# A change to a kernel

A Trainium2 kernel in raw Bass. Each change is traced through the code before it is run; then its result is given, and at the end why.

## The inputs

The reference program's inputs, by name, type and shape:

~~~text
x: float32 [16, 128, 128]
ctx_1024: float32 [16, 128, 128]
L0_xattn_Wq: float32 [128, 128]
L0_xattn_bq: float32 [128]
L0_xattn_Wk: float32 [128, 128]
L0_xattn_bk: float32 [128]
L0_xattn_Wv: float32 [128, 128]
L0_xattn_bv: float32 [128]
L0_xattn_Wo: float32 [128, 128]
L0_xattn_bo: float32 [128]
L0_ffn_Wr: float32 [128, 16]
L0_ffn_Wg: float32 [16, 128, 64]
L0_ffn_Wu: float32 [16, 128, 64]
L0_ffn_Wd: float32 [16, 64, 128]
L0_ffn_Sg: float32 [128, 128]
L0_ffn_Su: float32 [128, 128]
L0_ffn_Sd: float32 [128, 128]
~~~

## The kernel

This version passes the check below. Parts that the changes do not touch are left out, as marked.

~~~python
from contextlib import ExitStack
import numpy as np
import concourse.bass as bass
from concourse import mybir
F32 = mybir.dt.float32
F32R = mybir.dt.float32r
F16 = mybir.dt.float16
BF16 = mybir.dt.bfloat16
ALU = mybir.AluOpType
ACT = mybir.ActivationFunctionType
AX_X = mybir.AxisListType.X
P = 128
H, DH = 16, 8
HG = 4
NHG = H // HG
NB = 2
T = NB * P
E, FE = 16, 64
NCH = E * FE // P + 1
SHARED = NCH - 1
PAIRS = SHARED // 2
# ... lines 22 to 30 left out
def at_start(i):
    return isinstance(i, int) and i == 0
# ... lines 33 to 35 left out
def constants():
    i = np.arange(P)
    dist = ((BIAS_A + np.abs(i[:, None] - i[None, :])) / BIAS_SCALE).astype(np.float16)
    feature = np.arange(E * FE).reshape(SHARED, P)
    owner = np.arange(E).reshape(E // 2, 2).T.reshape(E)
    select = (owner[:, None, None] == feature[None] // FE).astype(np.float32)
    return {"c_ident": np.eye(P, dtype=np.float32), "c_dist": dist, "c_select": select}
def xattn_moe_kernel(nc, x, ctxT, wqkvoT, bqk, bv, bo, wgT, wuT, wd, wr, c_ident, c_dist, c_select, out):
    NG = x.shape[1] // NB
# ... lines 45 to 50 left out
    with stack:
# ... lines 52 to 55 left out
        def sem(name):
            return stack.enter_context(nc.semaphore(name))
        x_all = sb("x_all", [P, NG * NB, P])
        x1_all = sb("x1_all", [P, NG * NB, P])
        wT = sb("wT", [P, 4, P])
# ... lines 61 to 69 left out
        select = sb("select", [ER, SHARED, P])
# ... lines 71 to 73 left out
        bias_T = sb("bias_T", [P, 2, HG * P])
        neg_half, eps_sb = sb("neg_half", [P, NB]), sb("eps_sb", [P, NB])
        ctx_all = sb("ctx_all", [P, NG * T])
        ctx_g = sb("ctx_g", [P, T])
        stats1, mv1 = sb("stats1", [P, NB, 6]), sb("mv1", [P, NB, 2])
        ve1, rstd1 = sb("ve1", [P, NB]), sb("rstd1", [P, NB])
        xn, xnT = sb("xn", [P, NB, P]), sb("xnT", [P, T])
        qk_parts = sb("qk_parts", [P, 2, 2, T], F16)
        stacks_sb = sb("stacks_sb", [AROWS, 2, 2, H, T], F16)
# ... lines 83 to 96 left out
        x2_hi, x2_lo = sb("x2_hi", [P, T], F32R), sb("x2_lo", [P, T], F32R)
# ... lines 98 to 103 left out
        cwT = sb("cwT", [E, T])
        select_r, cwT_r = sb("select_r", [ER, SHARED, P], F32R), sb("cwT_r", [ER, T], F32R)
        cwT_hi = sb("cwT_hi", [ER, T], F32R)
        crep = sb("crep", [P, NCH - 1, T])
        th, tg = sb("th", [P, 2, T]), sb("tg", [P, 2, T])
        hid = sb("hid", [P, 2, NCH, T])
        zero, ones16 = sb("zero", [P, 1]), sb("ones16", [P, 1])
        carrier, pool_carrier = sb("carrier", [P, 1]), sb("pool_carrier", [P, 2])
        qk_dram = nc.dram_tensor("qk_dram", [2, 5, P, T], F16, kind="Internal").ap()
        cw_dram = nc.dram_tensor("cw_dram", [NG, E, T], F32, kind="Internal").ap()
        ps_s = [psum("ps_s0", [P, 512]), psum("ps_s1", [P, 512])]
        ps_st = [psum("ps_st0", [P, 512]), psum("ps_st1", [P, 512])]
        ps_pv = psum("ps_pv", [P, 512])
        def scores_bank(a, g):
            return ps_st[g % 2 if at_start(a) else (g + 1) % 2]
        ps_up = [psum("ps_up0", [P, 2, T]), psum("ps_up1", [P, 2, T])]
        ps_m = psum("ps_m", [P, 512])
        ps_nm = ps_pv[0:2 * H, T:T + P // 2].bitcast(F16)
        ps_qk, ps_v, ps_k0 = ps_st[1], ps_s[1][:, 0:T], ps_s[0][:, 0:T]
        ps_x2T, ps_lg, ps_cwT = ps_st[0][:, 0:T], ps_st[0][:, T:T + NB * E], ps_pv[0:E, 0:T]
        ps_xT = ps_st[0][:, T:2 * T]
        ps_bias = (ps_up[0][:].rearrange("p k t -> p (k t)"), ps_m[:])
        ps_dn, ps_aT, ps_o = ps_m[:, 0:T], ps_m[:, T:T + P], ps_m[:, T + P:2 * T]
        ps_spread = [bank[:, i * T:(i + 1) * T] for bank in (ps_s[0], ps_s[1], ps_st[1], ps_st[0]) for i in range(2)]
        s_x, s_wqkvo, s_small, s_ident, s_dist, s_wg, s_wu, s_wd, s_x_rest, s_ctx_rest = (
            sem(n) for n in ("s_x", "s_wqkvo", "s_small", "s_ident", "s_dist", "s_wg", "s_wu", "s_wd", "s_x_rest",
                             "s_ctx_rest"))
        s_ctx, s_qd, s_kd, s_stack, s_cwd, s_out = (sem(n) for n in ("s_ctx", "s_qd", "s_kd", "s_stack", "s_cwd", "s_out"))
        s_crep = [sem("s_crep0"), sem("s_crep1")]
        s_nm = [sem("s_nm0"), sem("s_nm1")]
        wd_half, dve_setup, act_setup = sem("wd_half"), sem("dve_setup"), sem("act_setup")
        xT_mm, q_mm, k_mm, v_mm, s_mm, nm_mm, st_mm, pv_mm, pvT_mm, aT_mm, o_mm, x2T_mm, lg_mm, cwT_mm, up_mm, dn_mm = (
            sem(n) for n in ("xT_mm", "q_mm", "k_mm", "v_mm", "s_mm", "nm_mm", "st_mm", "pv_mm", "pvT_mm", "aT_mm", "o_mm",
                             "x2T_mm", "lg_mm", "cwT_mm", "up_mm", "dn_mm"))
        xT_sb, qkhi_sb, nm_sb, exp_sb, pvev_sb, aT_sb, x2hi_sb, lexp_sb, cwT_sb, tanh_sb = (
            sem(n) for n in ("xT_sb", "qkhi_sb", "nm_sb", "exp_sb", "pvev_sb", "aT_sb", "x2hi_sb", "lexp_sb", "cwT_sb",
                             "tanh_sb"))
        st1_sb, mv1_sb, xn_sb, qklo_sb, v_sb, max_sb, nh_sb, ns_sb, rden_sb, attn_sb, x1_sb, st2_sb, mv2_sb, x2n_sb = (
            sem(n) for n in ("st1_sb", "mv1_sb", "xn_sb", "qklo_sb", "v_sb", "max_sb", "nh_sb", "ns_sb", "rden_sb",
                             "attn_sb", "x1_sb", "st2_sb", "mv2_sb", "x2n_sb"))
        x2lo_sb, lmax_sb, lsh_sb, route_sb, cw_sb, tg_sb, hid_sb, y_sb = (
            sem(n) for n in ("x2lo_sb", "lmax_sb", "lsh_sb", "route_sb", "cw_sb", "tg_sb", "hid_sb", "y_sb"))
        ve1_sb, rstd1_sb, xb_sb, ve2_sb, rstd2_sb, hc_sb, ctx_sb = (
            sem(n) for n in ("ve1_sb", "rstd1_sb", "xb_sb", "ve2_sb", "rstd2_sb", "hc_sb", "ctx_sb"))
        own = sem("pool_own")
# ... lines 149 to 155 stand in the diff
        ROUTE = 6
        def run_steps(eng, step):
            step(0, 1, 2, 3, 1)
            with eng.Fori(0, (NG - 4) // 2) as turn:
                for k in range(1, 3):
                    step(*(turn * 2 + (k + i) for i in range(4)), (k + 1) % 2)
            step(NG - 3, NG - 2, NG - 1, None, (NG - 2) % 2)
            step(NG - 2, NG - 1, None, None, (NG - 1) % 2)
        block = stack.enter_context(nc.Block())
        @block.sync
        def _(sp):
            def write_parts(p, buf):
                if not (at_start(p) or (isinstance(p, int) and p == 1)):
                    sp.wait_ge(st_mm, 2 * NHG * (p - 1))
# ... lines 170 to 176 left out
            def stack_k(p, buf):
                if at_start(p):
                    sp.wait_ge(act_pads, 1)
                elif isinstance(p, int) and p == 1:
                    sp.wait_ge(dve_pads, 2)
                sp.wait_ge(s_kd, 32 * p + 32)
                for plane, row in ((2, 0), (3, 2 * DH)):
                    src = bass.AP(qk_dram.tensor, (buf * 5 + plane) * (P * T), [[H * T, 2 * DH], [1, H * T]])
                    sp.dma_start(stacks_sb[row:row + 2 * DH, buf, 1].rearrange("r h t -> r (h t)"), src).then_inc(s_stack, 16)
            def stack_q(p, buf):
# ... lines 187 to 189 left out
                for row in (0, 2 * DH):
                    src = bass.AP(qk_dram.tensor, buf * 5 * (P * T), [[H * T, 2 * DH], [1, H * T]])
# ... lines 192 to 195 left out
            def spread_weights(f):
# ... lines 197 to 200 left out
                for part in range(2):
                    for odd in range(2):
                        src = bass.AP(cw_dram.tensor, f * (E * T) + (2 * odd + part) * (n * T), [[0, FE], [1, n * T]])
                        sp.dma_start(crep[FE * odd:FE * (odd + 1), n * part:n * part + n].rearrange("e c t -> e (c t)"),
                                     src).then_inc(s_crep[part], 16)
# ... lines 206 to 208 left out
            def load_more():
                sp.wait_ge(s_nm[0], 16)
                sp.wait_ge(s_nm[1], 16)
                sp.dma_start(ctx_all[:, 2 * T:4 * T], ctxT[:, 2 * T:4 * T]).then_inc(s_ctx, 16)
            def load_rest():
                sp.wait_ge(s_stack, 128)
                sp.dma_start(wd_sb[:], wd).then_inc(s_wd, 16)
                sp.dma_start(ctx_all[:, 4 * T:], ctxT[:, 4 * T:]).then_inc(s_ctx_rest, 16)
# ... lines 217 to 220 left out
            def step(f, a, p, q, abuf):
# ... lines 222 to 224 left out
                if p is not None: write_parts(p, 1 - abuf)
                if not at_start(a): shift_rows(a, 0, abuf)
                if p is not None: stack_k(p, 1 - abuf)
                if not at_start(a): shift_rows(a, 1, abuf)
                if p is not None: stack_q(p, 1 - abuf)
                if at_start(a): load_more()
                if f is not None:
                    spread_weights(f)
                if f is not None and not at_start(f):
# ... lines 234 to 236 left out
            sp.dma_start(wT[:], wqkvoT).then_inc(s_wqkvo, 16)
            sp.dma_start(bqk_sb[:], bqk).then_inc(s_wqkvo, 16)
            sp.dma_start(ctx_all[:, 0:2 * T], ctxT[:, 0:2 * T]).then_inc(s_ctx, 16)
# ... lines 240 to 250 left out
            store(NG - 2)
            store(NG - 1)
            sp.wait_ge(s_out, 16 * NG)
        @block.tensor
        def _(pe):
            mm = nc.tensor.matmul
            def keep_clock(n, bank=None):
                for _ in range(n):
                    nc.tensor.transpose(ps_up[1][:, 0, 0:P] if bank is None else bank, ident[:], ident[:])
            def project_x(p):
                pe.wait_ge(xn_sb, p + 1)
                for b in range(NB):
                    last = nc.tensor.transpose(ps_xT[:, b * P:(b + 1) * P], xn[:, b, :], ident[:])
                last.then_inc(xT_mm, 1)
            def project_q(p):
                pe.wait_ge(xT_sb, p + 1)
# ... lines 267 to 273 stand in the diff
                    pe.wait_ge(s_wqkvo, 32)
# ... lines 275 to 281 stand in the diff
                    pe.wait_ge(max_sb, 2 * NHG * p)
                if isinstance(p, int) and p == 2:
                    pe.wait_ge(s_ctx_rest, 16)
                for b in range(NB):
                    last = mm(ps_v[:, b * P:(b + 1) * P], ctx_g[:, b * P:(b + 1) * P], wT[:, 2, :], start=True, stop=True)
                last.then_inc(v_mm, 1)
            def scores(a, b, g, buf):
                bank, n = ps_s[g % 2], 2 * NHG * a + NHG * b + g
                if b == 0 and g == 0:
                    pe.wait_ge(s_stack, 64 * a + 64)
                    if at_start(a):
                        pe.wait_ge(s_dist, 16)
                        pe.wait_ge(act_setup, 1)
                        pe.wait_ge(own, 6)
                        pe.wait_ge(dve_pads, 1)
                        pe.wait_ge(act_pads, 1)
                    elif isinstance(a, int) and a == 1:
# ... lines 299 to 307 stand in the diff
                    last = mm(bank[:, o:o + P], qs[buf][0:ZROWS, h, b * P:(b + 1) * P],
                              ks[buf][0:ZROWS, h, b * P:(b + 1) * P],
                              start=(g > 0), stop=True, skip_group_check=True)
                last.then_inc(s_mm, 1)
            def shift_T(a, b):
                pe.wait_ge(ns_sb, 2 * a + b + 1)
                if b == 1:
                    pe.wait_ge(nm_sb, 2 * a + 1)
                nc.tensor.transpose(ps_nm, nsplit[:, b, :, :].rearrange("p s h -> p (s h)"), ident16[:]).then_inc(nm_mm, 1)
            def bias(bank, g):
                h0, first, last = HG * g, True, None
                n_split = min(max(SPLIT_SLOPES - h0, 0), HG)
                n_small = min(max(SPLIT_SLOPES + SMALL_SLOPES - h0, 0), HG) - n_split
                if n_split:
                    for part in (slope_hi, slope_lo):
                        last = mm(bank[:, 0:n_split * P], dist16[:], part[:, h0:h0 + n_split, :], start=first, stop=False,
                                  skip_group_check=True)
                        first = False
                if n_small:
                    j = h0 + n_split - SPLIT_SLOPES
                    last = mm(bank[:, n_split * P:(n_split + n_small) * P], dist16[:], slope_small[:, j:j + n_small, :],
                              start=first, stop=False, skip_group_check=True)
# ... lines 330 to 337 left out
            def scores_T(a, b, g, buf, f=None):
                bank, n = scores_bank(a, g), 2 * NHG * a + NHG * b + g
                seeded = not at_start(a) and (b, g) in ((0, 0), (1, 0), (1, 1))
                if f is not None:
# ... lines 342 to 344 left out
                if seeded and b == 0:
                    pe.wait_ge(seed0_sb, a)
                elif seeded:
                    pe.wait_ge(seed1_sb, 2 * a + g - 1)
                elif not (at_start(a) and b == 0 and g < 2):
                    pe.wait_ge(exp_sb, n - 1)
# ... lines 351 to 356 left out
                for h in range(HG * g, HG * g + HG):
                    o = (h - HG * g) * P
                    last = mm(bank[:, o:o + P], ks[buf][:, h, b * P:(b + 1) * P], qs[buf][:, h, b * P:(b + 1) * P],
                              start=first, stop=True, skip_group_check=True)
                    first = False
                last.then_inc(st_mm, 1)
            def weigh_values(a, b, f=None):
                pe.wait_ge(exp_sb, 2 * NHG * a + NHG * (b + 1))
# ... lines 365 to 367 left out
                if f is not None:
# ... lines 369 to 371 left out
                for r in range(2):
                    n = (3, 1)[r]
                    for c in range(4):
                        h = 4 * c + 3 * r
                        last = mm(ps_pv[32 * c:32 * c + 32, r * 3 * P:(r * 3 + n) * P], v_aug[:, b, r, c, :],
                                  probs[:, b, h * P:(h + n) * P], start=True, stop=True, skip_group_check=True)
# ... lines 378 to 383 left out
            def attention_T(a, b, f):
                if at_start(a) and b == 0:
                    pe.wait_ge(bias_sb, 2)
# ... lines 387 to 389 left out
                if f is not None and not at_start(f):
                    pe.wait_ge(y_sb, f)
                nc.tensor.transpose(ps_aT, attn[:], ident[:]).then_inc(aT_mm, 1)
            def project_out(a, b):
                pe.wait_ge(aT_sb, 2 * a + b + 1)
                mm(ps_o, attnT[:], wT[:, 3, :], start=True, stop=True).then_inc(o_mm, 1)
# ... lines 396 to 400 left out
            def router(f):
                for b in range(NB):
                    for n, (u, w) in enumerate(((x2_lo, wr_hi), (x2_hi, wr_lo), (x2_hi, wr_hi))):
                        last = mm(ps_lg[:, b * E:(b + 1) * E], u[:, b * P:(b + 1) * P], w[:], start=(n == 0), stop=(n == 2))
                last.then_inc(lg_mm, 1)
            def weights_T(f, a):
                pe.wait_ge(cw_sb, f + 1)
                if a is not None:
# ... lines 409 to 412 left out
            def weights_T_twice(f):
                pe.wait_ge(cw_sb, f + 1)
                for row in (0, 32):
                    for b in range(NB):
                        last = mm(ps_pv[row:row + E, b * P:(b + 1) * P], cw[:, b, :], ident[:], start=True, stop=True,
                                  skip_group_check=True)
                last.then_inc(cwT_mm, 1)
            def up(f, c):
# ... lines 421 to 428 left out
                for k, weights in enumerate(gate_up):
                    for n, w in enumerate(weights):
                        mm(ps_up[c % 2][:, k, :], w[:, c, :], x2_hi[:], start=(k == 0 and n == 0), stop=False,
                           skip_group_check=True)
                if c == 0:
                    pe.wait_ge(x2lo_sb, f + 1)
                for k, (hi, _) in enumerate(gate_up):
                    last = mm(ps_up[c % 2][:, k, :], hi[:, c, :], x2_lo[:], start=False, stop=True, skip_group_check=True)
                last.then_inc(up_mm, 1)
            def down(f, chunks, buf, out_product=None, weighted_sb=None, by_dve=0):
                for c in chunks:
                    if c == 0:
                        if at_start(f):
                            pe.wait_ge(wd_half, 1)
                        elif out_product is None:
                            pe.wait_ge(y_sb, f)
                        if out_product is not None:
                            pe.wait_ge(x1_sb, 2 * out_product + 2)
                    if c == SHARED:
# ... lines 448 to 457 stand in the diff
                    last.then_inc(dn_mm, 1)
            def first():
                scores(0, 0, 0, 0)
                scores(0, 0, 1, 0)
                keep_clock(1)
                project_q(1)
                project_k(1)
# ... lines 465 to 486 left out
                scores_T(0, 1, 2, 0)
                scores_T(0, 1, 3, 0)
                attention_T(0, 0, None)
                weigh_values(0, 1)
                project_out(0, 0)
                project_v(1)
# ... lines 493 to 513 stand in the diff
                scores(a, 1, 1, abuf)
# ... lines 515 to 529 stand in the diff
            def second_half(f, a, p, q, abuf):
                up(f, 4)
                scores_T(a, 0, 2, abuf)
                weights_T(f, a)
                scores_T(a, 0, 3, abuf)
                up(f, 5)
                if not at_start(f): down(f - 1, (8,), abuf)
                scores_T(a, 1, 0, abuf)
                weigh_values(a, 0, f)
                scores_T(a, 1, 1, abuf)
                scores_T(a, 1, 2, abuf)
                values_T(a, 0)
                up(f, 6)
                scores_T(a, 1, 3, abuf)
                attention_T(a, 0, f)
                up(f, 7)
                weigh_values(a, 1)
                project_out(a, 0)
                if p is not None: project_v(p)
                values_T(a, 1)
# ... lines 550 to 556 stand in the diff
            project_x(0)
            keep_clock(3)
            project_q(0)
            keep_clock(5)
            project_v(0)
            keep_clock(5)
            project_x(1)
            keep_clock(24)
            bias_tiles()
            keep_clock(2)
            first()
            run_steps(pe, step)
            f, last = NG - 1, (NG - 1) % 2
            def spread(*chunks):
# ... lines 571 to 590 stand in the diff
            pe.wait_ge(cwT_sb, f + 2)
            pe.wait_ge(cwTlo_sb, 1)
            pe.wait_ge(select_sb, 1)
            spread(0, 1)
            up(f, 6)
            down(f - 1, (8,), 1 - last)
# ... lines 597 to 601 left out
            down(f, range(NCH), last, weighted_sb=hw_sb)
        @block.scalar
        def _(act):
            fn = nc.scalar.activation
            def x_T(p):
                act.wait_ge(xT_mm, p + 1)
                fn(xnT[:], ps_xT, ACT.Copy).then_inc(xT_sb, 1)
            def qk_first():
                act.wait_ge(s_wqkvo, 32)
                act.wait_ge(k_mm, 1)
                fn(qk_parts[:, 1, 0, :], ps_k0, ACT.Identity, bias=bqk_sb[:, 1:2]).then_inc(qkhi_sb, 1)
                x_T(0)
                act.wait_ge(dve_setup, 2)
                act.wait_ge(q_mm, 1)
                fn(qk_parts[:, 0, 0, :], ps_qk[:, 0:T], ACT.Identity, bias=bqk_sb[:, 0:1]).then_inc(qkhi_sb, 1)
            def qk_high(p, k):
                if k:
                    act.wait_ge(k_mm, p + 1)
                    act.wait_ge(s_kd, 32 * p)
                else:
                    act.wait_ge(q_mm, p + 1)
                    act.wait_ge(s_qd, 16 * p)
                fn(qk_parts[:, k, 0, :], ps_qk[:, k * T:(k + 1) * T], ACT.Identity, bias=bqk_sb[:, k:k + 1]).then_inc(qkhi_sb, 1)
            def shift_copy(a, b):
# ... lines 626 to 628 left out
                fn(nmT[:, b, :], ps_nm, ACT.Copy).then_inc(nm_sb, 1)
            def exponential(a, b, g):
                act.wait_ge(st_mm, 2 * NHG * a + NHG * b + g + 1)
                if g == 0 and not at_start(a):
                    act.wait_ge(pv_mm, 2 * a + b - 1)
                fn(probs[:, b, g * HG * P:(g + 1) * HG * P], scores_bank(a, g)[:], ACT.Exp).then_inc(exp_sb, 1)
            def seed_first(a, p):
                if p is not None:
                    act.wait_ge(qklo_sb, 2 * p + 2)
# ... lines 638 to 643 stand in the diff
                    act.wait_ge(pvT_mm, 2 * a + b)
                fn(pv_sb[:], ps_pv[:], ACT.Copy).then_inc(pvev_sb, 1)
            def attention_copy(a, b):
                act.wait_ge(aT_mm, 2 * a + b + 1)
                if not (at_start(a) and b == 0):
                    act.wait_ge(o_mm, 2 * a + b)
                fn(attnT[:], ps_aT, ACT.Copy).then_inc(aT_sb, 1)
            def norm2(a, b):
                act.wait_ge(nmr2_sb, 2 * a + b + 1)
                act.wait_ge(x1_sb, 2 * a + b + 1)
                if not at_start(a):
                    act.wait_ge(x2T_mm, a)
                fn(x2n[:, b, :], x1_all[:, a * NB + b, :], ACT.Identity, bias=nmr2[:, b:b + 1],
                   scale=rstd2[:, b:b + 1]).then_inc(x2n_sb, 1)
            def x2_high(f):
# ... lines 659 to 661 left out
                fn(x2_hi[:], ps_x2T, ACT.Copy).then_inc(x2hi_sb, 1)
            def router_exp(f):
# ... lines 664 to 666 left out
                fn(le[:], lsh[:], ACT.Exp).then_inc(lexp_sb, 1)
            def weights_copy(f):
# ... lines 669 to 671 left out
                fn(cwT[:], ps_cwT, ACT.Copy).then_inc(cwT_sb, 1)
            def tanh(f, c):
# ... lines 674 to 676 left out
                fn(th[:, c % 2, :], ps_up[c % 2][:, 0, :], ACT.Tanh, scale=0.5).then_inc(tanh_sb, 1)
            def up_weights_high():
                act.wait_ge(s_wu, 16)
                fn(wu_hi[:], wu_sb[:], ACT.Copy).then_inc(act_setup, 1)
            def first():
                qk_high(1, 1)
                qk_high(1, 0)
                shift_copy(0, 0)
                up_weights_high()
                shift_copy(0, 1)
                for b in range(NB):
                    for g in range(NHG):
                        exponential(0, b, g)
# ... lines 690 to 705 stand in the diff
                tanh(f, 2)
                seed_first(a, p)
                router_exp(f)
# ... lines 709 to 722 stand in the diff
                exponential(a, 1, 2)
                exponential(a, 1, 3)
                tanh(f, 6)
# ... lines 726 to 735 stand in the diff
            nc.scalar.preload_act_table(ACT.Exp)
            act.wait_ge(zero_sb, 2)
            fill(stacks_sb[:, 0, 1], zero)
            act.wait_ge(act_pads, 1)
            act.wait_ge(dve_pads, 1)
            fill(ks[0][ZROWS:AROWS], ones16)
# ... lines 742 to 746 left out
            for h in range(SPLIT_SLOPES):
                last = fn(slope_hi[:, h, :], ident[:], ACT.Copy, scale=float(m_hi[h]))
            last.then_inc(act_setup, 1)
            x_T(1)
            for h in range(SPLIT_SLOPES):
                fn(slope_lo[:, h, :], ident[:], ACT.Copy, scale=float(m_lo[h]))
            for j in range(SMALL_SLOPES):
                last = fn(slope_small[:, j, :], ident[:], ACT.Copy, scale=float(m[SPLIT_SLOPES + j]))
            last.then_inc(act_setup, 1)
            act.wait_ge(s_wg, 32)
            fn(wg_hi[:], wg_sb[:], ACT.Copy).then_inc(act_setup, 1)
            fn(wr_hi[:], wr_sb[:], ACT.Copy).then_inc(act_setup, 1)
            act.wait_ge(s_stack, 64)
            act.dma_start(wu_sb[:], wuT).then_inc(s_wu, 16)
            act.wait_ge(dve_pads, 2)
            fill(ks[1][ZROWS:AROWS], ones16)
            first()
            run_steps(act, step)
# ... lines 765 to 770 stand in the diff
            router_exp(f)
            tanh(f, 1)
            tanh(f, 2)
            tanh(f, 3)
            tanh(f, 4)
            act.wait_ge(cwT_mm, f + 1)
            act.wait_ge(pool_pads, 2)
            fn(cwT_hi[32:ER], ps_pv[32:ER, 0:T], ACT.Copy).then_inc(cwT_sb, 1)
            fn(cwT_r[0:E], ps_cwT, ACT.Copy).then_inc(cwT_sb, 1)
# ... lines 780 to 782 left out
        def _(dve):
# ... lines 784 to 786 left out
            def norm1_stats(p):
                if at_start(p):
                    dve.wait_ge(s_x, 16)
                elif isinstance(p, int) and p == 2:
                    dve.wait_ge(s_x, 32)
                elif isinstance(p, int) and p == 3:
                    dve.wait_ge(s_x_rest, 16)
                for b in range(NB):
                    v.bn_stats(stats1[:, b, :], x_all[:, p * NB + b, :]).then_inc(st1_sb, 1)
# ... lines 796 to 802 left out
            def norm1(p):
                dve.wait_ge(rstd1_sb, p + 1)
                dve.wait_ge(mv1_sb, NB * p + NB)
                if not at_start(p):
                    dve.wait_ge(xT_mm, p)
                for b in range(NB):
                    last = v.scalar_tensor_tensor(out=xn[:, b, :], in0=x_all[:, p * NB + b, :], scalar=mv1[:, b, 0:1],
                                                  in1=rstd1[:, b:b + 1].to_broadcast([P, P]), op0=ALU.subtract, op1=ALU.mult)
                last.then_inc(xn_sb, 1)
            def qk_low(p, k):
                if at_start(p):
                    dve.wait_ge(qkhi_sb, 2 - k)
                else:
                    dve.wait_ge(qkhi_sb, 2 * p + 2)
                    if k:
                        dve.wait_ge(s_kd, 32 * p)
                    else:
                        dve.wait_ge(s_qd, 16 * p)
                bank = ps_k0 if k and at_start(p) else ps_qk[:, k * T:(k + 1) * T]
                v.scalar_tensor_tensor(out=qk_parts[:, k, 1, :], in0=bank, scalar=bqk_sb[:, k:k + 1],
                                       in1=qk_parts[:, k, 0, :], op0=ALU.add, op1=ALU.subtract).then_inc(qklo_sb, 1)
# ... lines 824 to 834 left out
            def row_max(a, b, g):
                dve.wait_ge(s_mm, 2 * NHG * a + NHG * b + g + 1)
                v.tensor_reduce(nmax[:, b, HG * g:HG * g + HG], ps_s[g % 2][:].rearrange("p (h j) -> p h j", h=HG), AX_X, ALU.max,
                                negate=True).then_inc(max_sb, 1)
            def max_high(a, b):
                dve.wait_ge(max_sb, 2 * NHG * a + NHG * (b + 1))
                v.tensor_copy(nsplit[:, b, 0, :], nmax[:, b, :]).then_inc(nh_sb, 1)
            def max_low(a, b):
                dve.wait_ge(nh_sb, 2 * a + b + 1)
                v.tensor_tensor(nsplit[:, b, 1, :], nmax[:, b, :], nsplit[:, b, 0, :], ALU.subtract).then_inc(ns_sb, 1)
# ... lines 845 to 853 stand in the diff
                v.reciprocal(rden[:], bass.AP(ps_pv, 4 * DH - 1, [list(row), [P - 3, 4], [32, 4]])).then_inc(rden_sb, 1)
            def normalise(a, b):
                row = ps_pv[:].ap[0]
                dve.wait_ge(rden_sb, 2 * a + b + 1)
                if not (at_start(a) and b == 0):
                    dve.wait_ge(aT_mm, 2 * a + b)
# ... lines 860 to 890 left out
            def route(f, i):
                if i == 0:
                    dve.wait_ge(lexp_sb, f + 1)
                else:
                    dve.wait_ge(route_sb, ROUTE * f + i)
                if i == 0:
                    last = v.tensor_reduce(lsum[:], le[:], AX_X, ALU.add)
                elif i == 1:
                    last = v.reciprocal(lrec[:], lsum[:])
                elif i == 2:
                    last = v.tensor_tensor(pr[:, :, 0:E], le[:], lrec[:].unsqueeze(2).to_broadcast([P, NB, E]), ALU.mult)
                elif i == 3:
                    carry_wait()
                    for b in range(NB):
                        last = v.max(top8[:, b, :], pr[:, b, 0:E])
                elif i == 4:
                    last = v.tensor_copy(drop8[:, :, 0:2], top8[:, :, 0:2])
                elif i == 5:
                    carry_wait()
                    for b in range(NB):
                        last = v.match_replace(rest[:, b, :], drop8[:, b, :], pr[:, b, :], 0.0)
                else:
                    if not at_start(f):
                        dve.wait_ge(cwT_mm, f)
                    v.tensor_tensor(cw[:].rearrange("p b (o c) -> p b c o", o=2), pr[:, :, 0:E].rearrange("p b (c o) -> p b c o", o=2),
                                    rest[:, :, 0:E].rearrange("p b (c o) -> p b c o", o=2), ALU.subtract).then_inc(cw_sb, 1)
                    return
                last.then_inc(route_sb, 1)
# ... lines 919 to 922 left out
            def hidden(f, c, buf):
                dve.wait_ge(tg_sb, NCH * f + c + 1)
                v.tensor_tensor(hid[:, buf, c, :], tg[:, c % 2, :], ps_up[c % 2][:, 1, :], ALU.mult).then_inc(hid_sb, 1)
# ... lines 926 to 934 left out
            def first():
                for g in range(NHG):
                    row_max(0, 0, g)
                max_high(0, 0)
                max_low(0, 0)
                for g in range(NHG):
                    row_max(0, 1, g)
                max_high(0, 1)
                max_low(0, 1)
                qk_low(1, 1)
                qk_low(1, 0)
# ... lines 946 to 948 left out
                norm1_stats(2)
# ... lines 950 to 955 left out
                norm1(2)
# ... lines 957 to 959 left out
                norm2_mean(0, 1)
            def step(f, a, p, q, abuf):
                late = not at_start(f)
                row_max(a, 0, 0)
                row_max(a, 0, 1)
                if late:
# ... lines 966 to 993 stand in the diff
                gate(f, 3)
# ... lines 995 to 1012 stand in the diff
                hidden(f, 6, 1 - abuf)
                gate(f, 7)
                residual1(a, 0)
                hidden(f, 7, 1 - abuf)
                norm2_stats(a, 0)
                row_sums(a, 1)
                norm2_mean(a, 0)
                normalise(a, 1)
                if p is not None: values(p)
                residual1(a, 1)
                norm2_stats(a, 1)
                norm2_mean(a, 1)
# ... lines 1025 to 1027 left out
            norm1_stats(0)
            norm1_mean(0)
            dve.wait_ge(s_wqkvo, 32)
            v.tensor_scalar(wT[:, 0, :], wT[:, 0, :], q_scale, None, ALU.mult).then_inc(dve_setup, 1)
            v.tensor_scalar(bqk_sb[:, 0:1], bqk_sb[:, 0:1], q_scale, None, ALU.mult).then_inc(dve_setup, 1)
            norm1(0)
            qk_low(0, 1)
            norm1_stats(1)
            norm1_mean(1)
            qk_low(0, 0)
            norm1(1)
# ... lines 1039 to 1041 left out
            bias_copy(1)
            first()
            run_steps(dve, step)
            f, last = NG - 1, (NG - 1) % 2
            def weigh_chunk(c):
                dve.wait_ge(spread_mm, c // 2 + 1)
# ... lines 1048 to 1060 stand in the diff
            hidden(f, 0, last)
            router_shift(f)
            gate(f, 1)
            route(f, 0)
            hidden(f, 1, last)
            for i in range(1, 4):
                route(f, i)
            gate(f, 2)
            route(f, 4)
            hidden(f, 2, last)
            route(f, 5)
            route(f, 6)
            gate(f, 3)
            hidden(f, 3, last)
            gate(f, 4)
            hidden(f, 4, last)
            dve.wait_ge(cwT_sb, f + 1)
            v.tensor_tensor(cwT_r[32:ER], ps_pv[32:ER, 0:T], cwT_hi[32:ER].bitcast(F32), ALU.subtract).then_inc(cwTlo_sb, 1)
            gate(f, 5)
            hidden(f, 5, last)
# ... lines 1081 to 1084 left out
            hidden(f, 6, last)
# ... lines 1086 to 1088 left out
            hidden(f, 7, last)
# ... lines 1090 to 1092 left out
            hidden(f, 8, last)
# ... lines 1094 to 1097 left out
        def _(pool):
# ... lines 1099 to 1128 left out
            def copy_ctx(p):
                if at_start(p):
                    pool.wait_ge(s_ctx, 16)
                else:
                    if isinstance(p, int) and p == 2:
# ... lines 1134 to 1136 left out
                g.tensor_copy(ctx_g[:], ctx_all[:, bass.ds(p * T, T)]).then_inc(ctx_sb, 1)
            def weigh_experts(f, pair, buf):
                if pair in (0, PAIRS // 2):
                    pool.wait_ge(s_crep[2 * pair // PAIRS], 32 * f + 32)
                pool.wait_ge(hid_sb, NCH * f + 2 * pair + 2)
                for c in (2 * pair, 2 * pair + 1):
# ... lines 1143 to 1149 stand in the diff
                if p is not None:
                    copy_ctx(p)
# ... lines 1152 to 1160 stand in the diff
            g.memset(v_aug[:], 1.0).then_inc(own, 1)
            g.memset(pr[:, :, E:], -1.0).then_inc(own, 1)
            g.memset(drop8[:], -1.0).then_inc(own, 1)
            pool.wait_ge(own, 5)
            pool.wait_ge(zero_sb, 1)
            step(None, None, None, 0, 0)
# ... lines 1167 to 1169 left out
            inverse_deviation1(1)
            pool.wait_ge(s_ident, 16)
            pool.wait_ge(rstd1_sb, 2)
            g.tensor_copy(ident16[:], ident[:]).then_inc(own, 1)
            g.memset(select[:], 0.0).then_inc(pool_pads, 1)
            g.memset(cwT_r[:].bitcast(F32), 0.0).then_inc(pool_pads, 1)
# ... lines 1176 to 1183 stand in the diff
    import concourse.bacc as bacc
    from concourse.bass_utils import run_bass_kernel_spmd
    def rows(a):
        return np.ascontiguousarray(a)
    def by_dim(w):
        return np.asarray(w).reshape(H, DH, -1).transpose(2, 1, 0).reshape(P, P)
    x, ctx = np.asarray(x), np.asarray(ctx_1024)
    B = x.shape[0]
    arrays = {
        "x": rows(x.transpose(1, 0, 2)),
        "ctxT": rows(ctx.transpose(2, 0, 1).reshape(P, B * P)),
        "wqkvoT": rows(np.stack([by_dim(L0_xattn_Wq), by_dim(L0_xattn_Wk), np.asarray(L0_xattn_Wv).T,
                                 np.asarray(L0_xattn_Wo).T], axis=1)),
        "bqk": rows(np.stack([np.asarray(b).reshape(H, DH).T.reshape(P) for b in (L0_xattn_bq, L0_xattn_bk)], axis=1)),
# ... lines 1198 to 1214 left out
~~~

## The check

Each version is built for the chip and then run in the instruction-level simulator with its race detector on. The run must end, and the outputs must be finite and agree with the reference within bounds. A version can fail by a data race, a semaphore race, a deadlock, NaN or inf, wrong values, a read of memory that it has not written, or a refusal by the build. The simulator fills memory that was never written with NaN and refuses most reads of bytes that still belong to an earlier tile. The race detector takes semaphore waits and drains, with what follows from them, as order. Queue order serves between TensorE's matmuls and transposes, except in the row-tile case below; on another engine it does not order a compute instruction's write after an earlier compute instruction's read, whatever the distance. It also counts as data races, when nothing orders them, two engines on one PSUM bank and 32-partition quadrant, reads included; two matmuls from different row tiles of one tiling mode into one bank and quadrant; and two Pool instructions in which different Q7 cores both read or both write the same 16 partitions, the cores being counted from each operand's start partition. A wait on an engine's compute instruction covers its earlier compute instructions. Most reads of SBUF or PSUM bytes last written under another tensor's name are refused, padding included.

## Change 1, to the kernel above

~~~diff
--- before.py
+++ after.py
@@ -149,7 +149,7 @@
         s_select, select_sb, cwTlo_sb, spread_mm, hw_sb = (
             sem(n) for n in ("s_select", "select_sb", "cwTlo_sb", "spread_mm", "hw_sb"))
         bias_mm, bias_sb = sem("bias_mm"), sem("bias_sb")
-        seed0_sb, seed1_sb = sem("seed0_sb"), sem("seed1_sb")
+        seed0_sb, seed1_sb, seeds_sb = sem("seed0_sb"), sem("seed1_sb"), sem("seeds_sb")
         nmr2_sb, minus_sb, hv_sb = sem("nmr2_sb"), sem("minus_sb"), sem("hv_sb")
         zero_sb, dve_pads, act_pads, pool_pads = (
             sem(n) for n in ("zero_sb", "dve_pads", "act_pads", "pool_pads"))
@@ -267,7 +267,7 @@
                 if at_start(p):
                     pe.wait_ge(dve_setup, 2)
                     pe.wait_ge(s_wqkvo, 32)
-                mm(ps_qk[:, 0:T], wT[:, 0, :], xnT[:], start=True, stop=True, skip_group_check=True).then_inc(q_mm, 1)
+                mm(ps_qk[:, 0:T], wT[:, 0, :], xnT[:], start=at_start(p), stop=True, skip_group_check=True).then_inc(q_mm, 1)
             def project_k(p):
                 if at_start(p):
                     pe.wait_ge(s_ctx, 16)
@@ -275,7 +275,7 @@
                 elif isinstance(p, int) and p == 2:
                     pe.wait_ge(s_ctx, 32)
                 mm(ps_k0 if at_start(p) else ps_qk[:, T:2 * T], wT[:, 1, :], ctx_all[:, bass.ds(p * T, T)],
-                   start=at_start(p), stop=True, skip_group_check=True).then_inc(k_mm, 1)
+                   start=True, stop=True, skip_group_check=True).then_inc(k_mm, 1)
             def project_v(p):
                 pe.wait_ge(ctx_sb, p + 1)
                 if not at_start(p):
@@ -299,9 +299,11 @@
                         pe.wait_ge(act_pads, 3)
                 elif b == 0 and g == 1:
                     pe.wait_ge(v_sb, a + 1)
-                else:
+                elif g > 0 or at_start(a):
                     pe.wait_ge(max_sb, n - 1)
-                if g == 0:
+                if g == 0 and not at_start(a):
+                    pe.wait_ge(seeds_sb, 2 * a - 1 + b)
+                elif g == 0:
                     mm(bank[:], dist16[:], slope_hi[:, 0:HG, :], start=True, stop=False, skip_group_check=True)
                 for h in range(HG * g, HG * g + HG):
                     o = (h - HG * g) * P
@@ -448,10 +450,10 @@
                         pe.wait_ge(hid_sb, NCH * f + NCH)
                     elif weighted_sb is not None:
                         pe.wait_ge(weighted_sb, c + 1)
-                    elif by_dve and 2 <= c < 2 + by_dve:
-                        pe.wait_ge(hv_sb, c - 1)
+                    elif by_dve and 4 <= c < 4 + by_dve:
+                        pe.wait_ge(hv_sb, c - 3)
                     else:
-                        pe.wait_ge(hc_sb, SHARED * f + c + 1 - by_dve)
+                        pe.wait_ge(hc_sb, SHARED * f + c + 1 - (by_dve if c > 4 else 0))
                     for b in range(NB):
                         last = mm(ps_dn[:, b * P:(b + 1) * P], hid[:, buf, c, b * P:(b + 1) * P], wd_sb[:, c, :],
                                   start=(c == 0 and b == 0), stop=(c == SHARED), skip_group_check=True)
@@ -493,21 +495,20 @@
                 values_T(0, 1)
                 attention_T(0, 1, None)
                 project_x(2)
-                project_out(0, 1)
             def step(f, a, p, q, abuf):
                 def late_down(*chunks):
                     if not at_start(f): down(f - 1, chunks, abuf, f)
                 scores(a, 0, 0, abuf)
+                project_out(f, 1)
                 scores(a, 0, 1, abuf)
                 if p is not None:
+                    project_k(p)
                     project_q(p)
-                    project_k(p)
-                late_down(0)
-                late_down(1)
+                late_down(0, 1, 2, 3)
                 scores(a, 0, 2, abuf)
                 scores(a, 0, 3, abuf)
                 expert_in_T(f)
-                late_down(2)
+                late_down(4, 5)
                 up(f, 0)
                 up(f, 1)
                 scores(a, 1, 0, abuf)
@@ -515,15 +516,12 @@
                 shift_T(a, 0)
                 router(f)
                 up(f, 2)
-                late_down(3)
-                late_down(4)
                 scores(a, 1, 2, abuf)
                 scores(a, 1, 3, abuf)
                 up(f, 3)
-                late_down(5)
+                late_down(6)
                 scores_T(a, 0, 0, abuf)
                 scores_T(a, 0, 1, abuf, f=f)
-                late_down(6)
                 late_down(7)
                 shift_T(a, 1)
                 second_half(f, a, p, q, abuf)
@@ -550,7 +548,6 @@
                 up(f, 8)
                 attention_T(a, 1, f)
                 if q is not None: project_x(q)
-                project_out(a, 1)
             pe.wait_ge(s_ident, 16)
             keep_clock(7)
             project_k(0)
@@ -571,20 +568,19 @@
                 for c in chunks:
                     last = mm(ps_spread[c], select_r[:, c, :], cwT_r[:], start=True, stop=True, skip_group_check=True)
                 last.then_inc(spread_mm, 1)
+            project_out(f, 1)
             keep_clock(6, ps_st[1][:, 0:P])
-            down(f - 1, (0, 1), 1 - last, f)
-            down(f - 1, (2, 3), 1 - last, by_dve=2)
+            down(f - 1, range(4), 1 - last, f)
+            down(f - 1, (4, 5), 1 - last, by_dve=2)
             expert_in_T(f)
             keep_clock(5, ps_st[1][:, 0:P])
             up(f, 0)
             router(f)
             up(f, 1)
             up(f, 2)
-            down(f - 1, (4,), 1 - last, by_dve=2)
             up(f, 3)
-            down(f - 1, (5,), 1 - last, by_dve=2)
+            down(f - 1, (6,), 1 - last, by_dve=2)
             up(f, 4)
-            down(f - 1, (6,), 1 - last, by_dve=2)
             weights_T_twice(f)
             up(f, 5)
             down(f - 1, (7,), 1 - last, by_dve=2)
@@ -638,6 +634,14 @@
                 if isinstance(a, int) and a == 1:
                     act.wait_ge(bias_sb, 2)
                 fn(ps_st[1][:], bias_T[:, 0, :], ACT.Copy).then_inc(seed0_sb, 1)
+            def seed_second(a, g):
+                act.wait_ge(exp_sb, 2 * NHG * a + NHG + g - 1)
+                fn(ps_st[(g + 1) % 2][:], bias_T[:, g, :], ACT.Copy).then_inc(seed1_sb, 1)
+            def seed_scores(a, b):
+                act.wait_ge(max_sb, 2 * NHG * a + (NHG - 1 if b else -1))
+                if isinstance(a, int) and a == 1 and b == 0:
+                    act.wait_ge(bias_sb, 2)
+                fn(ps_s[0][:], bias_T[:, 0, :], ACT.Copy).then_inc(seeds_sb, 1)
             def values_copy(a, b):
                 act.wait_ge(pv_mm, 2 * a + b + 1)
                 if not (at_start(a) and b == 0):
@@ -690,16 +694,18 @@
                         if (b, g) == (1, 0): values_copy(0, 0)
                 attention_copy(0, 0)
                 values_copy(0, 1)
+                seed_scores(1, 0)
                 attention_copy(0, 1)
                 x_T(2)
-                norm2(0, 0)
                 act.wait_ge(s_wd, 16)
                 fn(wd_sb[:], wd_sb[:], ACT.Copy, scale=0.5).then_inc(wd_half, 1)
             def step(f, a, p, q, abuf):
+                if p is not None: qk_high(p, 1)
+                norm2(f, 0)
+                if p is not None: qk_high(p, 0)
                 norm2(f, 1)
-                if p is not None: qk_high(p, 1)
                 x2_high(f)
-                if p is not None: qk_high(p, 0)
+                seed_scores(a, 1)
                 tanh(f, 0)
                 tanh(f, 1)
                 shift_copy(a, 0)
@@ -709,14 +715,16 @@
                 tanh(f, 3)
                 exponential(a, 0, 0)
                 shift_copy(a, 1)
-                second_half(f, a, q)
-            def second_half(f, a, q):
+                second_half(f, a, p, q)
+            def second_half(f, a, p, q):
                 exponential(a, 0, 1)
                 tanh(f, 4)
                 exponential(a, 0, 2)
                 weights_copy(f)
+                seed_second(a, 0)
                 exponential(a, 0, 3)
                 tanh(f, 5)
+                seed_second(a, 1)
                 exponential(a, 1, 0)
                 values_copy(a, 0)
                 exponential(a, 1, 1)
@@ -726,10 +734,10 @@
                 attention_copy(a, 0)
                 tanh(f, 7)
                 values_copy(a, 1)
+                if p is not None: seed_scores(p, 0)
                 attention_copy(a, 1)
                 if q is not None: x_T(q)
                 tanh(f, 8)
-                norm2(a, 0)
             def fill(tile, column):
                 words = tile.bitcast(F32)
                 fn(words, bass.AP(column, 0, [[1, words.shape[0]]] + [[0, n] for n in words.shape[1:]]), ACT.Copy).then_inc(act_pads, 1)
@@ -765,6 +773,7 @@
             f = NG - 1
             act.wait_ge(s_select, 32)
             fn(select_r[:], select[:], ACT.Copy).then_inc(select_sb, 1)
+            norm2(f, 0)
             norm2(f, 1)
             x2_high(f)
             tanh(f, 0)
@@ -845,9 +854,6 @@
             def bias_copy(g):
                 dve.wait_ge(bias_mm, g + 1)
                 v.tensor_copy(bias_T[:, g, :], ps_bias[g]).then_inc(bias_sb, 1)
-            def seed(a, g):
-                dve.wait_ge(exp_sb, 2 * NHG * a + NHG + g - 1)
-                v.tensor_copy(ps_st[(g + 1) % 2][:], bias_T[:, g, :]).then_inc(seed1_sb, 1)
             def row_sums(a, b):
                 dve.wait_ge(pvT_mm, 2 * a + b + 1)
                 row = ps_pv[:].ap[0]
@@ -966,28 +972,28 @@
                     gate(f - 1, 8)
                     hidden(f - 1, 8, abuf)
                 row_max(a, 0, 2)
+                if p is not None: qk_low(p, 1)
                 x2_low(f)
                 row_max(a, 0, 3)
                 max_high(a, 0)
+                if p is not None: qk_low(p, 0)
+                max_low(a, 0)
                 gate(f, 0)
-                max_low(a, 0)
                 hidden(f, 0, 1 - abuf)
-                if p is not None: qk_low(p, 1)
                 row_max(a, 1, 0)
-                if p is not None: qk_low(p, 0)
                 gate(f, 1)
                 row_max(a, 1, 1)
                 hidden(f, 1, 1 - abuf)
                 router_max(f)
-                row_max(a, 1, 2)
                 router_shift(f)
                 gate(f, 2)
                 hidden(f, 2, 1 - abuf)
+                row_max(a, 1, 2)
+                route(f, 0)
                 row_max(a, 1, 3)
                 max_high(a, 1)
-                route(f, 0)
+                route(f, 1)
                 max_low(a, 1)
-                route(f, 1)
                 route(f, 2)
                 second_half(f, a, p, q, abuf)
             def second_half(f, a, p, q, abuf):
@@ -995,18 +1001,16 @@
                 route(f, 3)
                 hidden(f, 3, 1 - abuf)
                 route(f, 4)
-                if q is not None: norm1_stats(q)
                 route(f, 5)
                 route(f, 6)
                 gate(f, 4)
+                if q is not None: norm1_stats(q)
+                hidden(f, 4, 1 - abuf)
                 if q is not None: norm1_mean(q)
-                hidden(f, 4, 1 - abuf)
-                seed(a, 0)
-                seed(a, 1)
                 gate(f, 5)
-                if q is not None: norm1(q)
                 hidden(f, 5, 1 - abuf)
                 if not at_start(f): residual2(f - 1)
+                if q is not None: norm1(q)
                 row_sums(a, 0)
                 normalise(a, 0)
                 gate(f, 6)
@@ -1048,13 +1052,13 @@
                 dve.wait_ge(hid_sb, NCH * f + c + 1)
                 v.tensor_tensor(hid[:, last, c, :], hid[:, last, c, :], ps_spread[c], ALU.mult).then_inc(hw_sb, 1)
             def weigh_late(c):
-                dve.wait_ge(s_crep[0], 32 * (f - 1) + 32)
+                dve.wait_ge(s_crep[1], 32 * (f - 1) + 32)
                 dve.wait_ge(hid_sb, NCH * (f - 1) + c + 1)
                 v.tensor_tensor(hid[:, 1 - last, c, :], hid[:, 1 - last, c, :], crep[:, c, :], ALU.mult).then_inc(hv_sb, 1)
             gate(f - 1, 8)
             hidden(f - 1, 8, 1 - last)
-            weigh_late(2)
-            weigh_late(3)
+            weigh_late(4)
+            weigh_late(5)
             x2_low(f)
             gate(f, 0)
             router_max(f)
@@ -1143,7 +1147,7 @@
                     g.tensor_tensor(hid[:, buf, c, :], hid[:, buf, c, :], crep[:, c, :], ALU.mult).then_inc(hc_sb, 1)
             def step(f, a, p, q, abuf):
                 if f is not None and not at_start(f):
-                    for pair in range(1, PAIRS):
+                    for pair in range(2, PAIRS):
                         weigh_experts(f - 1, pair, abuf)
                 if a is not None:
                     add_bo(a)
@@ -1152,9 +1156,11 @@
                 if q is not None:
                     inverse_deviation1(q)
                 if a is not None:
+                    if f is not None:
+                        weigh_experts(f, 0, 1 - abuf)
                     inverse_deviation2(a, 0)
                     if f is not None:
-                        weigh_experts(f, 0, 1 - abuf)
+                        weigh_experts(f, 1, 1 - abuf)
                     inverse_deviation2(a, 1)
             g.memset(neg_half[:], -0.5).then_inc(own, 1)
             g.memset(eps_sb[:], EPS).then_inc(own, 1)
@@ -1176,8 +1182,7 @@
             pool.wait_ge(own, 6)
             step(None, 0, 1, 2, 0)
             run_steps(pool, step)
-            for pair in range(2, PAIRS):
-                weigh_experts(NG - 2, pair, (NG - 2) % 2)
+            weigh_experts(NG - 2, PAIRS - 1, (NG - 2) % 2)
 def kernel(x, ctx_1024, L0_xattn_Wq, L0_xattn_bq, L0_xattn_Wk, L0_xattn_bk, L0_xattn_Wv, L0_xattn_bv, L0_xattn_Wo,
            L0_xattn_bo, L0_ffn_Wr, L0_ffn_Wg, L0_ffn_Wu, L0_ffn_Wd, L0_ffn_Sg, L0_ffn_Su, L0_ffn_Sd):
     import numpy as np
~~~

### Trace

1. The hunks in order.
 - Semaphore `seeds_sb` is added.
 - `project_q` takes `start=at_start(p)` and `project_k` takes `start=True`. Both write `ps_st[1]` for p >= 1.
 - `scores` with g == 0 and a >= 1 drops its bias matmul and `max_sb` wait and waits for `seeds_sb` >= 2a-1+b. The bank is `ps_s[0]`.
 - `down`: the DVE-weighted chunks become 4 and 5, with new `hc_sb` counts.
 - PE `first` and `second_half` lose `project_out(·,1)`. `step` gains `project_out(f, 1)` after `scores(a,0,0)`, issues `project_k` before `project_q`, and regroups `late_down`.
 - PE tail: `project_out(f, 1)` is added and the `down` calls are regrouped.
 - ACT: `seed_second` (`ps_st`, `seed1_sb`) and `seed_scores` (`ps_s[0]`, `seeds_sb`) are added; `norm2(·,0)` moves into `step` and the tail; `qk_high` is reordered.
 - DVE: `seed` is removed, `qk_low`, row maxima, routing and norm1 are reordered, and `weigh_late` moves to chunks 4 and 5 with `s_crep[1]`.
 - Pool: pair 1 moves into the same step as pair 0, and the tail keeps pair 3 only.

2. `seeds_sb` counts. ACT `first` calls `seed_scores(1, 0)`, giving 1. Step a=1 calls `seed_scores(a, 1)`, giving 2, then `seed_scores(p, 0)` with p=2, giving 3. PE needs 2a-1+b: (1,0) needs 1, (1,1) needs 2, (2,0) needs 3. At a = NG-1, p is None and no extra seed follows. The counts close.

3. Is a seed written over scores still being read? NHG = 4. `seed_scores(1,0)` waits for `max_sb` >= 7, which is `row_max(0,1,2)`, the last reader of `ps_s[0]`. `seed_scores(1,1)` waits for 8+3 = 11, which is `row_max(1,0,2)`. PE then waits for the seed before it writes. This closes for order.

4. Do the matmuls add to that seed? The preceding g=2 group issues each head with `start=(g > 0)`, that is True. By the Trainium skill's PSUM page, each such matmul clears the bits of the whole bank over the quadrants written, so only the last 128 columns keep set bits. The ACT seed sets none. With `start=False`, heads 0 to 2 therefore overwrite the seed and only head 3 adds. The result feeds only `nmax`, a softmax shift that numerator and denominator share. The size of the missing bias depends on left-out constants, so visible damage is not established.

5. `project_q` and `project_k` flags in `step`: k with start=True clears the bits of `ps_st[1]` and writes columns 256:512. q with start=False then finds clear bits in 0:256 and overwrites. The values are right there.

6. Does `first` have that order too? It does not. The unchanged lines are `project_q(1)` then `project_k(1)`. Earlier, `project_q(0)` with start=True set the bits on columns 0:256 of `ps_st[1]`. The printed calls between them touch other banks: `project_v(0)` uses `ps_s[1]`, `project_x(1)` uses `ps_st[0]`, `keep_clock` uses `ps_up[1]`, and the two `scores` calls use `ps_s`. The body of `bias_tiles` is left out, but its results are read from `ps_bias`, which is `ps_up[0]` and `ps_m`. On that basis `project_q(1)`, with `start=at_start(1)` False, adds q(1) onto q(0). Group 1 would get a wrong query: a value fault, visible when outputs are compared.

7. Does the swapped order in `step` keep readers off the bank while PE writes it? PE now runs:
 - `project_k(p)`: writes `ps_st[1]` columns 256:512 and increments `k_mm` to p+1.
 - `project_q(p)`: waits only for `xT_sb` >= p+1, writes `ps_st[1]` columns 0:256 on all partitions and increments `q_mm`.

 ACT opens its step with `qk_high(p, 1)`. Its waits are `act.wait_ge(k_mm, p + 1)` and `act.wait_ge(s_kd, 32 * p)`, then it reads `ps_qk[:, T:2T]`, the same bank and all four quadrants.

8. First trip, `step(0, 1, 2, 3, 1)`, p = 2. `k_mm` reaches 3 when the k matmul completes; that wait covers k and earlier PE work, not the q matmul behind it. `s_kd` >= 64 comes from the parts of groups 0 and 1 and says nothing about q(2). In the other direction, could PE's q wait for the ACT read? `xT_sb` >= 3 is met by `x_T(2)` in ACT `first`, which precedes `qk_high(2,1)` on ACT. So it supplies no edge from the read to the q write. `q_mm` >= 3 is awaited only by `qk_high(2,0)`, after the read.

9. Was the pair ordered before? PE had issued q and then k, so `k_mm` covered both writes. The swap removes exactly that cover. The two accesses touch disjoint columns, yet they are a TensorE write and a ScalarE read of one bank and quadrant. The Trainium skill's PSUM page says disjoint columns of one bank still collide, and the check counts such a pair as a data race. Middle trips such as p = 4 repeat the same waits with larger numbers. The last step with a p, `step(NG-3, NG-2, NG-1, None, …)`, repeats them too.

10. DVE on that bank: `qk_low(p,1)` waits for `qkhi_sb` >= 2p+2, the second `qk_high`, which itself waited for `q_mm`. That reader is ordered behind both matmuls.

11. Does the later `project_out(f,1)` deadlock? DVE `residual1(a,1)` needs it (its body is left out). PE reaches it after the next `scores(·,0,0)`, whose seed needs only row maxima and, at a = 1, bias copies already issued. `scores(·,0,1)` needs `v_sb`, and `values(p)` precedes `residual1(a,1)` on DVE. `late_down(0)` needs `x1_sb` >= 2f+2, produced after that projection. ACT `norm2(f,0)` needs only earlier DVE, Pool and PE work. No cycle appears.

12. `seed_second`: g=0 waits for `exp_sb` >= 8a+3, so `exponential(a,0,2)` has read `ps_st[1]`. g=1 waits for 8a+4, so `ps_st[0]` has been read. PE waits for `seed1_sb` 2a-1 and 2a; at a=1 these are 1 and 2, matching production. Closes.

13. Pool and `hc_sb`: PAIRS is 4, so a regular step finishes pairs 0 and 1 of f and pairs 2 and 3 of f-1. Counts stay 8f+c+1. In the tail, Pool adds only chunks 6 and 7. Chunk 6 waits for 8f+7-2 = 8f+5, the first increment after four. DVE gives `hv_sb` 1 and 2 for chunks 4 and 5, matching `c - 3`. `s_crep[1]` covers `crep` chunks 4 to 7. Closes.

14. Ranking. The race of steps 7 to 9 comes from missing order on every schedule and is met in the first regular step. The accumulation of step 6 spoils values but raises nothing until outputs are compared. With the race detector on, the unordered `project_q(2)` write against the `qk_high(2,1)` read of `ps_st[1]` should be reported first.

Verdict before the run: it fails with a data race (chance of passing: 3 in 100).

### Result

The version failed with a data race.

~~~text
PsumBankConflict: PSUM bank conflict (core 0): Activation READ(ps_st1) and the earlier PE WRITE(ps_st1) both use PSUM bank 3, partitions 0-31, and nothing orders them: the earlier instruction is PE instruction #206 and engine Activation is only synchronized with PE instructions through #205.
Prior Instruction I-610 :  PE Matmult wait:S[xT_sb]>=3 out=[dt.float32@ps_st1_set:[[512, 128], [1, 256]]] in=[dt.float32@xnT_set:[[256, 128], [1, 256]], dt.float32@wT_set:[[512, 128], [1, 128]]] start_tensor_calc=False stop_tensor_calc=True tile_size=(128, 128) tile_position=(0, 0)  update:S[q_mm]++1
Current Instruction I-2254 : ACT Activation wait:S[s_kd]>=64 out=[dt.float16@qk_parts_set+512:[[1024, 128], [1, 256]]] in=[dt.float32@ps_st1_set+256:[[512, 128], [1, 256]], dt.float32@bqk_sb_set+1:[[2, 128], [1, 1]], 1, 0] func=ActivationFunctionType.Identity  update:S[qkhi_sb]++1
~~~

## Trying a fix

Steps 7 to 9: PE #206 is `project_q(2)` (`xT_sb`>=3); ACT I-2254 is `qk_high(2, 1)`, covered only through #205, the k matmul. Restoring q then k lets `k_mm` cover both and, with the old flags, mends step 6. Step 4's cleared bits are mended too.

~~~diff
--- before.py
+++ after.py
@@ -268,5 +268,5 @@
                     pe.wait_ge(dve_setup, 2)
                     pe.wait_ge(s_wqkvo, 32)
-                mm(ps_qk[:, 0:T], wT[:, 0, :], xnT[:], start=at_start(p), stop=True, skip_group_check=True).then_inc(q_mm, 1)
+                mm(ps_qk[:, 0:T], wT[:, 0, :], xnT[:], start=True, stop=True, skip_group_check=True).then_inc(q_mm, 1)
             def project_k(p):
                 if at_start(p):
@@ -276,5 +276,5 @@
                     pe.wait_ge(s_ctx, 32)
                 mm(ps_k0 if at_start(p) else ps_qk[:, T:2 * T], wT[:, 1, :], ctx_all[:, bass.ds(p * T, T)],
-                   start=True, stop=True, skip_group_check=True).then_inc(k_mm, 1)
+                   start=at_start(p), stop=True, skip_group_check=True).then_inc(k_mm, 1)
             def project_v(p):
                 pe.wait_ge(ctx_sb, p + 1)
@@ -310,5 +310,5 @@
                     last = mm(bank[:, o:o + P], qs[buf][0:ZROWS, h, b * P:(b + 1) * P],
                               ks[buf][0:ZROWS, h, b * P:(b + 1) * P],
-                              start=(g > 0), stop=True, skip_group_check=True)
+                              start=(g > 0 and h == HG * g), stop=True, skip_group_check=True)
                 last.then_inc(s_mm, 1)
             def shift_T(a, b):
@@ -503,6 +503,6 @@
                 scores(a, 0, 1, abuf)
                 if p is not None:
+                    project_q(p)
                     project_k(p)
-                    project_q(p)
                 late_down(0, 1, 2, 3)
                 scores(a, 0, 2, abuf)
~~~

The wait on `k_mm` now follows both writes of `ps_st[1]`, and q(1) overwrites q(0). In `scores`, only the first head of a later group clears the bank's bits; the other heads overwrite and leave all 512 columns set, so group 0 adds to its seed. No semaphore count changes. The remaining risk is a second race or an unclosed wait among the many moved calls, whose bodies are partly left out; the printed counts close. Chance of passing: 85 in 100.

The patched version failed with a data race.

~~~text
RaceCondition: Single-core race (core 0)
READ(crep) without proper synchronization with prior op WRITE(crep) that updates s_crep1 to 208, but this READ only waited on s_crep1 >= 192. The prior op is SDMA packets on HWDGE queue of SP (qSPDynamicHW) engines 0,1,2,3,4,5,6,7,8,9,10,11,12,13,14,15 (#125 on engine 0).
Prior Instruction I-331 :  SP DMACopy out=[dt.float32@crep_set+1024:[[2048, 64], [1, 1024]]] in=[dt.float32@cw_dram_set+25600:[[0, 64], [1, 1024]]] queue=qSPDynamicHW mode=Copy oob_is_err=True cce_op=AluOpType.bypass single_packet=False ant_dge_precooked=False  update:S[s_crep1]+=16
Current Instruction I-4423 :  PL TensorTensor wait:S[hid_sb]>=62 out=[dt.float32@hid_set+1536:[[4608, 128], [1, 256]]] in=[dt.float32@hid_set+1536:[[4608, 128], [1, 256]], dt.float32@crep_set+1536:[[2048, 128], [1, 256]]] op=AluOpType.mult  update:S[hc_sb]++1
~~~

### A second try, on top of the first

The run shows the `ps_st1` race gone; a later fault that it hid now shows. Pool's read is I-4423: `hid_sb`>=62 is 9*6+2*3+2, so it is `weigh_experts(6, 3, 0)` with NG = 8, and `crep_set+1536` is chunk 6. SP's I-331 writes chunks 4 to 7 on partitions 0 to 63 and brings `s_crep1` to 208. Group 6 is complete only at 32*6+32 = 224; Pool last waited for 192, group 5. `weigh_experts` waits for `s_crep` only at pairs 0 and `PAIRS // 2`. The change's tail line calls pair 3 alone, so pair 2's wait is lost; DVE's wait in `weigh_late` does not order Pool. Pool needs its own wait for 224 before that call. In steps, pairs 1 and 3 follow pairs 0 and 2, so no other printed place slips.

~~~diff
--- before.py
+++ after.py
@@ -1183,4 +1183,5 @@
             step(None, 0, 1, 2, 0)
             run_steps(pool, step)
+            pool.wait_ge(s_crep[1], 32 * (NG - 2) + 32)
             weigh_experts(NG - 2, PAIRS - 1, (NG - 2) % 2)
 def kernel(x, ctx_1024, L0_xattn_Wq, L0_xattn_bq, L0_xattn_Wk, L0_xattn_bk, L0_xattn_Wv, L0_xattn_bv, L0_xattn_Wo,
~~~

The new wait holds Pool until both `s_crep[1]` transfers of group 6 have given their full 224, so chunks 6 and 7 read landed bytes. SP issues these in the last step, before the tail, and the same count already gates `weigh_late` on DVE, so no deadlock should follow. What remains is a fault later in the tail or a value difference that the race hid; the printed tail counts for `hc_sb` and `hv_sb` agree. Chance of passing: 90 in 100.

The patched version passed the check.

The run confirms that the Pool wait cures the `crep` race, and the check passes; the patched version was not run on a chip. Given up is k before q in `step`, with its flags. No run tested the `scores` flag or the `project_q` and `project_k` flags alone. The first forecast's "the printed counts close" is false: the Pool tail had no wait for `s_crep[1]` >= 224.

## Why change 1 failed

The rule that decides the first fault is in the check and on the Trainium skill's PSUM page: two engines on one bank and 32-partition quadrant conflict when nothing orders their accesses, even in disjoint columns. Before the change the k matmul came last, so the wait on `k_mm` covered both writes.

The second fault turns on a rule of the Trainium skill's DMA page: only the full completion count says that a DMA's data has landed. Another engine's wait for that count does not serve, unless something orders the reader after it. Before the change the Pool tail began with pair 2, whose wait on `s_crep[1]` also stood before pair 3.

A chip would be harmed whenever the accesses to `ps_st[1]` overlap: the PSUM page gives `PSUM_COLLISION`, status 1004 and mostly wrong data for the reader.

The trace in hindsight. The trace's verdict was right. Step 8 decided it, after step 7 set out the order.

Step 13 is false in its closing "Closes.": `s_crep[1]` does cover `crep` chunks 4 to 7, but the new Pool tail runs pair 3 without a wait on it. The first try left this in place, and its run reported it. The patched version adds `pool.wait_ge(s_crep[1], 32 * (NG - 2) + 32)`.

Steps 4 and 6 name further faults, not run separately. The patched version has neither: it uses `start=(g > 0 and h == HG * g)` and q with `start=True`. Step 6 rested partly on the left-out `bias_tiles` body. Step 4's numeric effect stays open.

To carry over. When two matmuls into one PSUM bank swap issue order, check that what each other engine awaits before touching the bank is raised by the later matmul or by something ordered after it, or that the later matmul waits for that access, and move the start flags with the order. When a loop over pairs is shortened, check whether a dropped trip held the only wait for data that the remaining trips read.
